# A change to a kernel

A Trainium2 kernel in raw Bass. Each change is traced through the code before it is run; then its result is given, and at the end why.

## The inputs

From the reference program:

~~~python
kernel_name = 'mk_adaln_attn_ffn_d1_seqx_r8_5ad9c4'
~~~

The reference program's inputs, by name, type and shape:

~~~text
x: float32 [128, 32, 256]
cond_2048: float32 [128, 256]
L0_cond_rms_weight: float32 [256]
L0_cond_Wk: float32 [256, 256]
L0_cond_Wo: float32 [256, 256]
L0_cond_ln_gamma: float32 [256]
L0_cond_ln_beta: float32 [256]
L0_attn_W_attn: float32 [256, 768]
L0_attn_b_attn: float32 [768]
L0_attn_W_proj: float32 [256, 256]
L0_attn_b_proj: float32 [256]
L0_cond2_W_ih: float32 [256, 768]
L0_cond2_W_hh: float32 [256, 768]
L0_cond2_b_ih: float32 [768]
L0_cond2_b_hh: float32 [768]
L0_ffn_weight: float32 [256, 256]
L0_ffn_scale_weight: float32 [256]
L0_ffn_bias: float32 [256]
~~~

## The kernel

This version passes the check below. Parts that the changes do not touch are left out, as marked.

~~~python
from contextlib import ExitStack
import numpy as np
import concourse.bass as bass
from concourse import mybir
ALU = mybir.AluOpType
ACT = mybir.ActivationFunctionType
AX_X = mybir.AxisListType.X
F32 = mybir.dt.float32
I32 = mybir.dt.int32
F32R = mybir.dt.float32r
B, S, E = 128, 32, 256
NH, HD = 32, 8
NBLK = 8
P = 128
C = E // P
TB = P // S
GT = 4
GB = GT * TB
NG = B // GB
NT = B // TB
HG = 4
RH = 2
KH = P // RH // 8
NQ = NH // HG
HW = NQ // 2
GC = GT * P
GH = 2
TH = GT // GH
HT = TH * S
VW = NQ * HD
MASKED = -10000.0
EPS = 1e-6
SCALE = float(np.float32(1.0) / np.sqrt(np.float32(HD)))
QUADS = S // 4
CHAINS = ((0,), (1,), (2, 3, 4), (5, 6, 7))
CW = max(len(c) for c in CHAINS)
EARLY = 6
DMA = 16
LO_ROW = 32
MH = LO_ROW + GB
FILL_OFFSET = {("r", 0): 0, ("z", 0): 0, ("r", 1): 1, ("z", 1): 1, ("n", 0): 2, ("n", 1): 3}
V_GAMMA, V_BETA, V_BPROJ, V_FFNB, V_BIH, V_BHH, V_BQ, V_BK, V_BV = 0, 2, 4, 6, 8, 14, 20, 22, 24
NVEC = 26
R_Q, R_RMS, R_FSC = range(3)
NROW = 3
def shape_constants():
    q, k = np.arange(S)[:, None], np.arange(S)[None, :]
    causal = k <= q
    slope = 2.0 ** (-(8.0 / NH))
    fill = np.tile(np.where(causal, 0.0, MASKED - (k - q) * slope), (TB, 1))
    keep = np.tile(causal.astype(np.float32), (TB, 1))
    key = np.tile(np.exp((np.arange(S) - (S - 1)) * slope), P // S)[:, None]
# ... lines 53 to 61 left out
K_ID, K_FILL, K_KEEP, K_KEY, K_MEMBER = 0, P, P + S, P + 2 * S, P + 2 * S + 1
K_SHARE = K_MEMBER + MH
K_HEAD_KEY = K_SHARE + GC
NCONST = K_HEAD_KEY + HG
def adaln_attn_gru_ffn(nc, x_tok, x_feat, cond_t, wkwo, wqkv, wp, wih, whh, wf, vecs, rows, consts, v_dram, out):
    ctx = ExitStack()
    with ctx:
        def sb(name, shape, dt=F32):
            return ctx.enter_context(nc.sbuf_tensor(name, shape, dt))
        def sem(name):
            return ctx.enter_context(nc.semaphore(name))
        xf = sb("xf", [P, C, NG, S, GB])
# ... lines 74 to 89 left out
        wcol = sb("wcol", [P, NG])
        ra = sb("ra", [P, MH])
        share_r = sb("share_r", [P, GC], F32R)
        proj_r = sb("proj_r", [P, E], F32R)
        st = sb("st", [P, GT, 6])
        mv = sb("mv", [P, GT, 2])
        rstd = sb("rstd", [P, GT])
        centre = sb("centre", [P, GT])
        minus_half = sb("minus_half", [P, GT])
        minus_one = sb("minus_one", [P, GT])
        carrier = sb("carrier", [P, 3])
        table_probe = sb("table_probe", [P, 1])
        eps_t = sb("eps_t", [P, GT])
        wqr = sb("wqr", [P, E])
        w_kwo = sb("w_kwo", [P, C, 2 * E])
        w_p, w_f = (sb(n, [P, C, E]) for n in ("w_p", "w_f"))
        w_ih = sb("w_ih", [P, C, 3 * E])
        w_hh = sb("w_hh", [P, C, 3 * E])
        vec = sb("vec", [P, NVEC])
# ... lines 109 to 112 left out
        b_out = sb("b_out", [P, C])
# ... lines 114 to 116 left out
        with ExitStack() as first_group_only:
            w_qkv = first_group_only.enter_context(nc.sbuf_tensor("w_qkv", [P, C, 3 * E], F32))
            kw_ahead = first_group_only.enter_context(nc.sbuf_tensor("kw_ahead", [P, NG + 1, E], F32))
            blkT_odd = first_group_only.enter_context(nc.sbuf_tensor("blkT_odd", [P, C, GB, NBLK], F32))
        w_ih_r = [sb(f"w_ih_r{k}", [P, C, 3 * E], F32R) for k in range(2)]
        w_f_r = [sb(f"w_f_r{k}", [P, C, E], F32R) for k in range(2)]
        with ExitStack() as attention_only:
            kbd = attention_only.enter_context(nc.sbuf_tensor("kbd", [P, C, KH, GC], F32))
            vbd = attention_only.enter_context(nc.sbuf_tensor("vbd", [P, HG + 1, GH, TB, TH * VW], F32))
            qn = attention_only.enter_context(nc.sbuf_tensor("qn", [P, 2, C, GC], F32))
            kn = attention_only.enter_context(nc.sbuf_tensor("kn", [P, C, GC], F32))
            vn = attention_only.enter_context(nc.sbuf_tensor("vn", [P, GH, HG, TH * VW], F32))
            sc = attention_only.enter_context(nc.sbuf_tensor("sc", [P, 2, NH * S], F32))
            pT = attention_only.enter_context(nc.sbuf_tensor("pT", [P, NQ, P], F32))
            xg = attention_only.enter_context(nc.sbuf_tensor("xg", [P, GT, E], F32))
            y = attention_only.enter_context(nc.sbuf_tensor("y", [P, GT, E], F32))
            masked = attention_only.enter_context(nc.sbuf_tensor("masked", [P, NH * S], F32))
# ... lines 134 to 142 left out
        Q_COLS, K_COLS, V_COLS = (slice(m * E, (m + 1) * E) for m in range(3))
# ... lines 144 to 149 left out
        ps_s = ctx.enter_context(nc.psum_tensor("ps_s", [P, 1024], F32))
        ps_t = ctx.enter_context(nc.psum_tensor("ps_t", [P, 1024], F32))
        ps_o = ctx.enter_context(nc.psum_tensor("ps_o", [P, 512], F32))
        ps_m = ctx.enter_context(nc.psum_tensor("ps_m", [P, 512], F32))
        ps_a = ctx.enter_context(nc.psum_tensor("ps_a", [P, 1024], F32))
# ... lines 155 to 160 left out
        l_gru = sem("l_gru")
# ... lines 162 to 217 left out
        sc_out = sem("sc_out")
# ... lines 219 to 221 left out
        pt_mm = sem("pt_mm")
        pt_out = sem("pt_out")
        pv_mm = sem("pv_mm")
        den_inv = sem("den_inv")
        o_norm = sem("o_norm")
        ot_mm = sem("ot_mm")
        ot_out = sem("ot_out")
        x1_mm = sem("x1_mm")
        x1_out = sem("x1_out")
        w_ready = sem("w_ready")
        g_r = sem("g_r")
        g_z = sem("g_z")
        g_n = sem("g_n")
        n_filled = sem("n_filled")
        s_r = sem("s_r")
        s_z = sem("s_z")
        zc_done = sem("zc_done")
        zh_done = sem("zh_done")
        rh_done = sem("rh_done")
# ... lines 241 to 259 left out
        def blkT(k):
            return (blkT_even, blkT_odd)[k % 2]
        def product_bank(k):
            return {0: ps_a[:, 0:512], 1: ps_m[:, :], 2: ps_t[:, 0:512], 3: ps_t[:, 512:1024],
                    4: ps_s[:, 512:1024], 5: ps_m[:, :]}.get(k, ps_a[:, 0:512])
        def block_keys(k):
            return kw_ahead[:, k % 2, :] if k else kw_first[:, 0, :]
        def block_outs(k):
            return kw_ahead[:, k + 1, :] if k else kw_first[:, 1, :]
        def keys_and_outs(k):
            return kw_ahead[:, k % 2:k + 2:k + 1 - k % 2, :] if k else kw_first[:, :, :]
        def x_group(g):
            return x_tok[bass.ds(g * GT, GT), :, :].rearrange("t p e -> p t e")
        def gate_bank(which, m):
            return {"r": ps_s, "z": ps_t, "n": ps_a}[which][:, m * 512:(m + 1) * 512]
        def slot_of(which, m, t):
            return (t - FILL_OFFSET[which, m]) % 4
        def gate_part(which, m, t):
            slot = slot_of(which, m, t)
            return gate_bank(which, m)[:, slot * B:(slot + 1) * B]
        def x_pair(x, c, u):
            return x[:, c, 2 * u * B:(2 * u + 2) * B]
        def step_pair(c, u):
            return xf[:, c, :, 2 * u:2 * u + 2, :].rearrange("p g t b -> p t g b")
        def halves(p):
            def view(a, h):
                return a[:, h * 512:(h + 1) * 512].rearrange("p (h k) -> p h k", k=S)
            return [(h, view(masked, h), view(sc[:, p, :], h), mx[:, p, h * NH // 2:(h + 1) * NH // 2])
                    for h in range(2)]
        @block.sync
        def _(sp):
            def load_x(k):
                sp.dma_start(xf[:, :, k, :, :].rearrange("p c t b -> p c (t b)"), x_feat[k]).then_inc(l_xf[k], DMA)
            load_x(0)
            sp.dma_start(w_kwo[:, :, :], wkwo).then_inc(l_kwo, DMA)
# ... lines 295 to 308 left out
            def load_k(k, half):
                cols = slice(half * TH * P, (half + 1) * TH * P)
                for h in range(KH):
                    sp.dma_start(kbd[h:P:KH, :, h, cols], kn[h:P:KH, :, cols]).then_inc(k_in[half], DMA)
            def save_v(k, half):
                sp.dma_start(v_dram[bass.ds(k, 1), half, :, :, :].rearrange("o h p n -> p (o h) n"),
                             vn[:, half, :, :]).then_inc(v_saved, DMA)
            def load_v(k, half):
                for h in range(HG):
                    sp.dma_start(vbd[32 * h:32 * h + 32, h, half, :, :],
                                 v_dram[bass.ds(k, 1), half, h, :, :].rearrange("o (b s) n -> s (o b) n", b=TB)
                                 ).then_inc(v_in[half], DMA)
# ... lines 321 to 354 left out
            def store(f, m):
                sp.wait_ge(f_out, 4 * C * f + 4 * m + 4)
                sp.dma_start(out[f, :, m, :], ost[:, f % 2, m, :]).then_inc(stored[f % 2][m], DMA)
            def store_last(half):
                f = QUADS - 1
                cols = slice(2 * half * B, (2 * half + 2) * B)
                sp.wait_ge(f_out, 4 * C * f + 4 * half + 4)
                sp.dma_start(out[f, :, :, cols], ost[:, f % 2, :, cols]).then_inc(stored[f % 2][half], DMA)
# ... lines 363 to 371 left out
        def _(pool):
            nc.gpsimd.memset(oT[:, :, :], 0.0).then_inc(warm_zeros, 1)
            nc.gpsimd.memset(minus_half[:, :], -0.5).then_inc(pool_consts, 1)
            nc.gpsimd.memset(minus_one[:, :], -1.0).then_inc(pool_consts, 1)
            nc.gpsimd.memset(eps_t[:, :], EPS).then_inc(pool_consts, 1)
            nc.gpsimd.memset(proj_r[:, :].bitcast(F32), 0.0).then_inc(proj_zero, 1)
            nc.gpsimd.memset(kbd[:, :, :, :], 0.0).then_inc(zeroed, 1)
            pool.wait_ge(pool_consts, 3)
            def inverse_std(k):
                pool.wait_ge(bn_done, 2 * k + 4)
                pool.wait_ge(y_done, GT * k)
                nc.gpsimd.tensor_tensor(rstd[:, :], mv[:, :, 1], eps_t[:, :], ALU.add).then_inc(eps_added, 1)
                nc.gpsimd.tensor_tensor(centre[:, :], mv[:, :, 0], minus_one[:, :], ALU.mult).then_inc(mean_neg, 1)
                pool.wait_ge(eps_added, k + 2)
                nc.gpsimd.tensor_tensor(rstd[:, :], rstd[:, :], minus_half[:, :], ALU.pow).then_inc(std_done, 1)
                pool.wait_ge(mean_neg, k)
                pool.wait_ge(std_done, k + 2)
                nc.gpsimd.tensor_tensor(centre[:, :], centre[:, :], rstd[:, :], ALU.mult).then_inc(centre_done, 1)
            def inverse_std_half(h):
                tiles = slice(h * TH, (h + 1) * TH)
                pool.wait_ge(eps_added, h + 1)
                nc.gpsimd.tensor_tensor(rstd[:, tiles], rstd[:, tiles], minus_half[:, tiles],
                                        ALU.pow).then_inc(std_done, 1)
            def inverse_rms(j):
                cols = slice(CHAINS[j][0], CHAINS[j][-1] + 1)
                pool.wait_ge(c_mean, j + 1)
                nc.gpsimd.tensor_tensor(rinv[:, cols], rinv[:, cols], minus_half[:, 0:len(CHAINS[j])],
                                        ALU.pow).then_inc(c_pow, 1)
            def block_sums(k):
                pool.wait_ge(l_xf[k], DMA)
                if k > 1:
                    pool.wait_ge(kw_mm, k - 1)
                for c in range(C):
                    if k > 1:
                        pool.wait_ge(blk_sum, C * (k - 1) + c + 1)
                    four = xf[:, c, k, :, :].rearrange("p (n a w) b -> p n a w b", a=2, w=2)
                    nc.gpsimd.tensor_tensor(blk_pair[:, c, :, :, :], four[:, :, :, 0, :], four[:, :, :, 1, :],
                                            ALU.add).then_inc(blk_half, 1)
                for c in range(C):
                    pool.wait_ge(blk_half, C * (k - 1) + c + 1)
                    nc.gpsimd.tensor_tensor(blkT(k)[:, c, :, :].rearrange("p b n -> p n b"), blk_pair[:, c, :, 0, :],
                                            blk_pair[:, c, :, 1, :], ALU.add).then_inc(blk_sum, 1)
            def fill_ones():
                ones = vbd[:, HG, :, :, :].rearrange("p f b (n d) -> p (f b n) d", d=HD)
                pool.wait_ge(vbd_zero, 1)
                pool.wait_ge(l_small, 3 * DMA)
                nc.gpsimd.tensor_copy(ones[:, :, 0:HG], head_key.unsqueeze(1).to_broadcast([P, GT * TB * NQ, HG])
                                      ).then_inc(zeroed, 1)
# ... lines 420 to 427 left out
            block_sums(5)
            fill_ones()
            inverse_rms(2)
            inverse_std(1)
            def softmax_shift(n):
                _, kept, shifted, m = halves(n % 2)[1]
                pool.wait_ge(sc_max, 2 * n + 2)
                nc.gpsimd.tensor_tensor(shifted, kept, m.unsqueeze(2).to_broadcast([P, NH // 2, S]),
                                        ALU.subtract).then_inc(sc_sub[1], 1)
            def rest_of_gru_weights(i):
                w, w_r = (w_ih[:, i, :], [r[:, i, :] for r in w_ih_r]) if i < C else (
                    w_f[:, :, :], [r[:, :, :] for r in w_f_r])
                pool.wait_ge(w_hi, i + 1)
                nc.gpsimd.tensor_tensor(w_r[1], w, w_r[0], ALU.subtract).then_inc(w_lo, 1)
            softmax_shift(0)
            for g in range(NG):
                for i in range(GT):
                    n = GT * g + i
                    if i == 0 and g == 2:
                        inverse_rms(3)
                    if n + 1 < NT:
                        softmax_shift(n + 1)
                    if i == 1 and g + EARLY < NG:
                        block_sums(g + EARLY)
                    if i == 2 and g + 2 < NG:
                        inverse_std(g + 2)
                    if g == NG - 2 and i > 0:
                        rest_of_gru_weights(i - 1)
        @block.scalar
        def _(act):
            def copy_out(dst, src):
                return nc.scalar.activation(dst, src, ACT.Copy)
            def cond_out(k):
                act.wait_ge(kw_mm, k + 1)
                if k > 2:
                    act.wait_ge(kw_red, 2 * k - 2)
                copy_out(keys_and_outs(k), product_bank(k).rearrange("p (a e) -> p a e", a=2)).then_inc(kw_out, 1)
            def round_proj(k, bank, first=False):
                act.wait_ge(proj_mm, k + 1)
                if first:
                    act.wait_ge(proj_zero, 1)
                else:
                    act.wait_ge(r_mm, 2 * k)
                copy_out(proj_r[0:MH, :], bank).then_inc(proj_hi, 1)
            def cond_exp(j):
                rows_j = slice(0, len(CHAINS[j]))
                act.wait_ge(c_sub, j + 1)
                nc.scalar.activation(cT[rows_j, :], cT[rows_j, :], ACT.Exp).then_inc(c_exp, 1)
            def normalise_tokens(k, tiles=range(GT)):
                act.wait_ge(std_done, k + 2 if k else tiles[0] // TH + 1)
                act.wait_ge(centre_done, k + 2 if k else tiles[0] // TH + 1)
                for i in tiles:
                    nc.scalar.activation(y[:, i, :], y[:, i, :], ACT.Identity, bias=centre[:, i:i + 1],
                                         scale=rstd[:, i:i + 1]).then_inc(y_done, 1)
            def round_y(k, c):
                act.wait_ge(yt_mm, C * k + c + 1)
                copy_out(yT_r[0][:, c, :], ps_a[:, c * 512:(c + 1) * 512]).then_inc(yt_hi, 1)
            def q_chunk(k, m):
                act.wait_ge(q_mm, C * k + m + 1)
                if m == 0 and k >= 2:
                    act.wait_ge(sc_mm, 2 * GT * (k - 1))
                nc.scalar.activation(qn[:, k % 2, m, :], ps_a[:, m * GC:(m + 1) * GC], ACT.Identity,
                                     bias=bq[:, m:m + 1], scale=SCALE).then_inc(q_out, 1)
            def k_chunk(k, m):
                act.wait_ge(k_mm, C * k + m + 1)
                if m == 0 and k >= 1:
                    for half in range(GH):
                        act.wait_ge(k_in[half], KH * DMA * k)
                nc.scalar.activation(kn[:, m, :], ps_a[:, m * GC:(m + 1) * GC], ACT.Identity,
                                     bias=b_qkv[:, C + m:C + m + 1], scale=1.0).then_inc(k_out, 1)
            def v_half(k, half):
                act.wait_ge(v_mm, 2 * k + half + 1)
                if half == 0:
                    act.wait_ge(v_saved, 2 * DMA * k)
                nc.scalar.activation(vn[:, half, :, :].rearrange("p h (t w) -> p t h w", t=TH),
                                     ps_a[:, half * 512:(half + 1) * 512].rearrange("p (t h w) -> p t h w", t=TH, h=HG),
                                     ACT.Identity, scale=key_factor).then_inc(v_out, 1)
            def softmax_exp(n, p):
                for h in range(2):
                    act.wait_ge(sc_sub[h], n + 1)
                    part = sc[:, p, h * 512:(h + 1) * 512]
                    nc.scalar.activation(part, part, ACT.Exp).then_inc(sc_exp, 1)
            def probs_out(n):
                for h in range(2):
                    act.wait_ge(pt_mm, 2 * n + h + 1)
                    act.wait_ge(pv_mm, n)
                    copy_out(pT[:, h * HW:(h + 1) * HW, :].rearrange("p q n -> p (q n)"),
                             ps_t[:, h * 512:(h + 1) * 512]).then_inc(pt_out, 1)
            def attn_out(n):
                act.wait_ge(ot_mm, n + 1)
                copy_out(oT[:, :, :].rearrange("p c n -> p (c n)"), ps_m[:, 0:E]).then_inc(ot_out, 1)
            def round_weights(cols):
                for c in range(C):
                    nc.scalar.activation(w_qkv_r[0][:, c, cols], w_qkv[:, c, cols], ACT.Identity,
                                         scale=vec[:, V_GAMMA + c:V_GAMMA + c + 1]).then_inc(wqkv_hi, 1)
            act.wait_ge(warm_zeros, 1)
            copy_out(vbd[:, :, :, :, :].rearrange("p f h b n -> p (f h b) n"),
                     oT[:, 0, :].unsqueeze(1).to_broadcast([P, (HG + 1) * GH * TB, TH * VW])).then_inc(vbd_zero, 1)
            cond_out(0)
            act.wait_ge(l_small, 3 * DMA)
# ... lines 528 to 554 left out
            normalise_tokens(1)
            cond_out(5)
            softmax_exp(0, 0)
            def tile_step(g, i):
                n = GT * g + i
                last_group = g + 1 == NG
                if i == 0 and not last_group:
                    round_y(g + 1, 0)
                    round_y(g + 1, 1)
                if n == NT - 1:
                    probs_out(n)
                if n > 0:
                    attn_out(n - 1)
                if n < NT - 1:
                    probs_out(n)
                if i == 0 and not last_group:
                    k_chunk(g + 1, 0)
                if i == 0 and g in (0, 2):
                    cond_exp(2 + g // 2)
                if i == 0 and not last_group:
                    k_chunk(g + 1, 1)
                if i == 1 and not last_group:
                    q_chunk(g + 1, 0)
                    q_chunk(g + 1, 1)
                if i == 1 and g + 2 < NG:
                    round_proj(g + 2, proj_ps)
                if i == 2 and not last_group:
                    v_half(g + 1, 0)
                    v_half(g + 1, 1)
                if i == 3 and g + 2 < NG:
                    normalise_tokens(g + 2)
                if i == 3 and g + EARLY < NG:
                    cond_out(g + EARLY)
                if n + 1 < NT:
                    softmax_exp(n + 1, (n + 1) % 2)
                if g == NG - 2 and i <= C:
                    if i == 0:
                        act.wait_ge(wqkv_lo, 3 * C)
                        act.wait_ge(proj_mm, NG)
                        act.wait_ge(w_ready, 2)
                    if i < C:
                        copy_out(w_ih_r[0][:, i, :], w_ih[:, i, :]).then_inc(w_hi, 1)
                    else:
                        copy_out(w_f_r[0][:, :, :], w_f[:, :, :]).then_inc(w_hi, 1)
# ... lines 599 to 603 left out
            def sigmoid(t, gate):
                dst, mm, done, b0 = {"r": (rg, g_r, s_r, 0), "z": (zg, g_z, s_z, 2)}[gate]
                act.wait_ge(mm, t + 1)
                for c in range(C):
                    nc.scalar.activation(dst[:, c, :], gate_part(gate, c, t), ACT.Sigmoid,
                                         bias=brz[:, b0 + c:b0 + c + 1]).then_inc(done, 1)
            def candidate(t):
                for c in range(C):
                    act.wait_ge(npre_done, C * t + c + 1)
                    nc.scalar.activation(ng[:, c, :], npre[:, c, :], ACT.Tanh).then_inc(n_done, 1)
            def round_state(t):
                f, slot = t // 4, t % 4
                if slot == 0 and f >= 2:
                    act.wait_ge(f_mm, 2 * f - 2)
                act.wait_ge(h_done, C * t + C)
                copy_out(h_r[0][:, f % 2, :, slot * B:(slot + 1) * B], hT[:, t % 2, :, :]).then_inc(h_hi, 1)
            def round_input(u):
                for c in range(C):
                    copy_out(x_pair(x_r[0], c, u).rearrange("p (t g b) -> p t g b", t=2, g=NG), step_pair(c, u)
                             ).then_inc(x_hi, 1)
            act.wait_ge(x1_out, C * (B // TB))
            for u in range(2):
                round_input(u)
# ... lines 627 to 637 left out
        def _(dve):
            dve.wait_ge(l_xf[0], DMA)
            for c in range(C):
                nc.vector.tensor_reduce(blkT(0)[:, c, :, :].rearrange("p b n -> p n b"),
                                        xf[:, c, 0, :, :].rearrange("p (n w) b -> p n b w", w=S // NBLK),
                                        axis=AX_X, op=ALU.add).then_inc(blk_sum, 1)
            dve.wait_ge(l_small, 3 * DMA)
            nc.vector.tensor_tensor(wqr[:, :], row[:, R_Q, :], row[:, R_RMS, :], ALU.mult).then_inc(wq_done, 1)
            def cond_sums(k):
                keys, col = block_keys(k), slice(k, k + 1)
                dve.wait_ge(kw_out, k + 1)
                nc.vector.tensor_tensor_reduce(out=junk[:, 0, :], in0=keys, in1=keys, scale=1.0, scalar=0.0,
                                               op0=ALU.mult, op1=ALU.add, accum_out=ssq[:, col]).then_inc(kw_red, 1)
                nc.vector.tensor_tensor_reduce(out=junk[:, 1, :], in0=keys, in1=wqr[:, :], scale=1.0, scalar=0.0,
                                               op0=ALU.mult, op1=ALU.add, accum_out=dotq[:, col]).then_inc(kw_red, 1)
            def cond_mean(j):
                cols = slice(CHAINS[j][0], CHAINS[j][-1] + 1)
                dve.wait_ge(kw_red, 2 * CHAINS[j][-1] + 2)
                nc.vector.tensor_scalar(rinv[:, cols], ssq[:, cols], 1.0 / E, EPS, ALU.mult, ALU.add).then_inc(c_mean, 1)
            def cond_scores(j):
                cols = slice(CHAINS[j][0], CHAINS[j][-1] + 1)
                dve.wait_ge(c_pow, j + 1)
                nc.vector.tensor_tensor(cs[:, cols], dotq[:, cols], rinv[:, cols], ALU.mult).then_inc(c_dot, 1)
            def chain_rows(j):
                w = len(CHAINS[j])
                return (w, ps_o[0:w, 320:320 + P].rearrange("g (b n) -> g b n", n=NBLK),
                        cT[0:w, :].rearrange("g (b n) -> g b n", n=NBLK), cmx[0:w, :], csum[0:w, :])
            def cond_shift(j):
                w, row_ps, cTv, top, _ = chain_rows(j)
                dve.wait_ge(c_row, j + 1)
                nc.vector.tensor_reduce(top, row_ps, axis=AX_X, op=ALU.max).then_inc(c_max, 1)
                dve.wait_ge(c_max, j + 1)
                nc.vector.tensor_tensor(cTv, row_ps, top.unsqueeze(2).to_broadcast([w, GB, NBLK]),
                                        ALU.subtract).then_inc(c_sub, 1)
# ... lines 672 to 680 left out
            def keep_weights(j):
                dve.wait_ge(c_col, j + 1)
                nc.vector.tensor_copy(wcol[:, CHAINS[j][0]:CHAINS[j][-1] + 1],
                                      ps_o[:, 320 + P:320 + P + len(CHAINS[j])]).then_inc(weights_kept, 1)
            def select_blocks(k):
                if k < 2:
                    dve.wait_ge(c_col, k + 1)
                    weights = ps_o[:, 320 + P:321 + P]
                else:
                    dve.wait_ge(weights_kept, 1 if k < 5 else 2)
                    weights = wcol[:, k:k + 1]
                nc.vector.tensor_scalar(ra[:, :], member, weights, None, ALU.mult).then_inc(ra_ready, 1)
            def rest_of_proj(k, bank):
                dve.wait_ge(proj_hi, k + 1)
                nc.vector.tensor_tensor(proj_r[LO_ROW:MH, :], bank[LO_ROW:MH, :], proj_r[LO_ROW:MH, :],
                                        ALU.subtract).then_inc(proj_lo, 1)
            def add_proj_half(k, h, banks):
                if h == 0:
                    dve.wait_ge(l_xg, DMA * (k + 1))
                    dve.wait_ge(yt_mm, C * k)
                dve.wait_ge(r_mm, 2 * k + h + 1)
                nc.vector.tensor_tensor(y[:, 2 * h:2 * h + 2, :].rearrange("p t e -> p (t e)"),
                                        xg[:, 2 * h:2 * h + 2, :].rearrange("p t e -> p (t e)"),
                                        banks[:, h * 512:(h + 1) * 512], ALU.add).then_inc(z_done, 1)
            def add_proj(k, banks):
                for h in range(2):
                    add_proj_half(k, h, banks)
# ... lines 708 to 721 left out
            def centre_half(h):
                part = slice(h * TH, (h + 1) * TH)
                dve.wait_ge(std_done, h + 1)
                nc.vector.scalar_tensor_tensor(centre[:, part], mv[:, part, 0], -1.0, rstd[:, part],
                                               ALU.mult, ALU.mult).then_inc(centre_done, 1)
            def token_stats(k):
                for i in range(GT):
                    dve.wait_ge(z_done, 2 * k + i // 2 + 1)
                    last = nc.vector.bn_stats(st[:, i, :], y[:, i, :])
                last.then_inc(bn_done, 1)
            def mean_and_variance(k):
                dve.wait_ge(bn_done, 2 * k + 3)
                nc.vector.memset(carrier[:, 2:3], 0.0)
                for i in range(GT):
                    last = nc.vector.bn_aggr(mv[:, i, :], st[:, i, :])
                last.then_inc(bn_done, 1)
            def rest_of_weights(done, cols):
                for c in range(C):
                    dve.wait_ge(wqkv_hi, C * (done - 1) + c + 1)
                    nc.vector.scalar_tensor_tensor(
                        w_qkv_r[1][:, c, cols], w_qkv[:, c, cols], vec[:, V_GAMMA + c:V_GAMMA + c + 1],
                        w_qkv_r[0][:, c, cols], ALU.mult, ALU.subtract).then_inc(wqkv_lo, 1)
            def rest_of_y(k):
                for c in range(C):
                    dve.wait_ge(yt_hi, C * k + c + 1)
                    nc.vector.tensor_tensor(yT_r[1][:, c, :], ps_a[:, c * 512:(c + 1) * 512], yT_r[0][:, c, :],
                                            ALU.subtract).then_inc(yt_lo, 1)
            def all_biases():
                dve.wait_ge(beta_mm, 1)
                nc.vector.tensor_tensor(b_qkv[:, :], shift_ps, vec[:, V_BQ:V_BQ + 3 * C],
                                        ALU.add).then_inc(b_qkv_done, 1)
                dve.wait_ge(b_qkv_done, 1)
                nc.vector.tensor_scalar(bq[:, :], b_qkv[:, 0:C], SCALE, None, ALU.mult).then_inc(w_ready, 1)
# ... lines 755 to 763 left out
            def softmax_max(n, p):
                for h, kept, _, m in halves(p):
                    dve.wait_ge(sc_out, 2 * n + h + 1)
                    nc.vector.tensor_reduce(m, kept, axis=AX_X, op=ALU.max).then_inc(sc_max, 1)
            def softmax_shift(n, p):
                _, kept, shifted, m = halves(p)[0]
                dve.wait_ge(sc_max, 2 * n + 1)
                nc.vector.tensor_tensor(shifted, kept, m.unsqueeze(2).to_broadcast([P, NH // 2, S]),
                                        ALU.subtract).then_inc(sc_sub[0], 1)
            def normalise(n):
                dve.wait_ge(pv_mm, n + 1)
                o5 = ps_o[:, 0:NQ * 40].rearrange("p (q s d) -> p q s d", q=NQ, s=HG + 1)
                nc.vector.reciprocal(rden[:, :].rearrange("p (q s) -> p q s", s=HG),
                                     o5[:, :, HG, 0:HG]).then_inc(den_inv, 1)
                dve.wait_ge(den_inv, n + 1)
                nc.vector.tensor_tensor(
                    on[:, :].rearrange("p (s q d) -> p q s d", q=NQ, s=HG), o5[:, :, 0:HG, :],
                    rden[:, :].rearrange("p (q s) -> p q s", s=HG).unsqueeze(3).to_broadcast([P, NQ, HG, HD]),
                    ALU.mult).then_inc(o_norm, 1)
            def residual(n, g, i):
                dve.wait_ge(x1_mm, n + 1)
                for c in range(C):
                    xs = xf[:, c, bass.ds(g, 1), :, i * TB:(i + 1) * TB].rearrange("p o t b -> p (o b) t")
                    nc.vector.scalar_tensor_tensor(
                        xs, ps_m[:, E + c * P:E + (c + 1) * P].rearrange("p (b t) -> p b t", b=TB),
                        b_out[:, c:c + 1], xs, ALU.add, ALU.add).then_inc(x1_out, 1)
            dve.wait_ge(wq_done, 1)
            cond_sums(0)
# ... lines 792 to 816 left out
            nc.vector.tensor_tensor(b_out[:, :], bias_ps, vec[:, V_BPROJ:V_BPROJ + C],
                                    ALU.add).then_inc(b_out_done, 1)
            rest_of_weights(3, V_COLS)
            rest_of_proj(1, proj_ps_1)
# ... lines 821 to 830 left out
            def gru_constants():
                dve.wait_ge(l_gru, 4 * DMA)
                nc.vector.tensor_tensor(w_f[:, :, :], w_f[:, :, :], row[:, R_FSC, :].unsqueeze(1).to_broadcast([P, C, E]),
                                        ALU.mult).then_inc(w_ready, 1)
                nc.vector.tensor_tensor(brz[:, :], vec[:, V_BIH:V_BIH + 4], vec[:, V_BHH:V_BHH + 4],
                                        ALU.add).then_inc(w_ready, 1)
            def tile_step(g, i):
                n = GT * g + i
                norm_ahead = g + 2 < NG
                if n > 0:
                    normalise(n - 1)
                if i == 0 and g + 5 < NG:
                    cond_sums(g + 5)
                if i == 0 and g == 2:
                    cond_mean(3)
                if i == 1 and g in (0, 2):
                    cond_normalise(2 + g // 2)
                if n + 1 < NT:
                    softmax_mask(n + 1, (n + 1) % 2)
                if i == 0 and g + 1 < NG:
                    rest_of_y(g + 1)
                if norm_ahead and i == 2:
                    add_proj(g + 2, ps_a)
                if i == 0 and g == 2:
                    cond_scores(3)
                if i == 1 and g in (0, 2):
                    keep_weights(2 + g // 2)
                if norm_ahead and i == 1:
                    select_blocks(g + 2)
                if norm_ahead and i == 2:
                    token_stats(g + 2)
                if n + 1 < NT:
                    softmax_max(n + 1, (n + 1) % 2)
                    softmax_shift(n + 1, (n + 1) % 2)
                if i == 0 and g in (0, 2):
                    cond_shift(2 + g // 2)
                if norm_ahead and i == 2:
                    mean_and_variance(g + 2)
                if n > 0:
                    residual(n - 1, (n - 1) // GT, (n - 1) % GT)
                if g == 1 and i == 3:
                    gru_constants()
                if norm_ahead and i == 1:
                    rest_of_proj(g + 2, proj_ps)
            for g in range(NG):
                for i in range(GT):
                    tile_step(g, i)
            normalise(NT - 1)
            residual(NT - 1, NG - 1, GT - 1)
            def state(t):
# ... lines 881 to 884 left out
                for c in range(C):
                    dve.wait_ge(s_r, C * t + c + 1)
                    nc.vector.scalar_tensor_tensor(rg[:, c, :], ps_o[:, c * B:(c + 1) * B],
                                                   vec[:, V_BHH + 4 + c:V_BHH + 5 + c], rg[:, c, :],
                                                   ALU.add, ALU.mult).then_inc(rh_done, 1)
                for c in range(C):
                    dve.wait_ge(rh_done, C * t + c + 1)
                    nc.vector.scalar_tensor_tensor(npre[:, c, :], gate_part("n", c, t),
                                                   vec[:, V_BIH + 4 + c:V_BIH + 5 + c], rg[:, c, :],
                                                   ALU.add, ALU.add).then_inc(npre_done, 1)
                dve.wait_ge(s_z, C * t + C)
                nc.vector.tensor_scalar(zc[:, :, :], zg[:, :, :], -1.0, 1.0, ALU.mult, ALU.add).then_inc(zc_done, 1)
                nc.vector.tensor_tensor(zh[:, :, :], zg[:, :, :], old, ALU.mult).then_inc(zh_done, 1)
                dve.wait_ge(zc_done, t + 1)
# ... lines 899 to 902 left out
                for c in range(C):
                    dve.wait_ge(nz_done, C * t + c + 1)
                    nc.vector.tensor_tensor(new[:, c, :], ng[:, c, :], zh[:, c, :], ALU.add).then_inc(h_done, 1)
            def rest_of_state(t):
                f, part = t // 4, slice(t % 4 * B, (t % 4 + 1) * B)
                dve.wait_ge(h_hi, t + 1)
                nc.vector.tensor_tensor(h_r[1][:, f % 2, :, part], hT[:, t % 2, :, :], h_r[0][:, f % 2, :, part],
                                        ALU.subtract).then_inc(h_lo, 1)
            def rest_of_input(u):
                for c in range(C):
                    dve.wait_ge(x_hi, C * u + c + 1)
                    lo, hi = (x_pair(x, c, u).rearrange("p (t g b) -> p t g b", t=2, g=NG)
                              for x in (x_r[1], x_r[0]))
                    nc.vector.tensor_tensor(lo, step_pair(c, u), hi, ALU.subtract).then_inc(x_lo, 1)
            def emit_step(f, m, e, src):
                nc.vector.scalar_tensor_tensor(
                    ost[:, f % 2, m, e * B:(e + 1) * B].rearrange("p (g b) -> p g b", g=NG),
                    src.rearrange("p (g b) -> p g b", g=NG),
                    vec[:, V_FFNB + m:V_FFNB + m + 1], xf[:, m, :, 4 * f + e, :],
                    ALU.add, ALU.add).then_inc(f_out, 1)
            def emit(f, m):
                if f >= 2:
                    dve.wait_ge(stored[f % 2][m], DMA * (f // 2))
                dve.wait_ge(f_mm, C * f + m + 1)
                for e in range(4):
                    emit_step(f, m, e, ps_m[:, e * B:(e + 1) * B])
# ... lines 929 to 953 left out
        def _(pe):
            def block_product(k, c):
                bank = product_bank(k)
                pe.wait_ge(blk_sum, C * k + c + 1)
                last = nc.tensor.matmul(bank, blkT(k)[:, c, :, :].rearrange("p b n -> p (b n)"), w_kwo[:, c, :],
                                        start=(c == 0), stop=(c == C - 1))
                if c == C - 1:
                    last.then_inc(kw_mm, 1)
            def block_products(k):
                for c in range(C):
                    block_product(k, c)
            def cond_row(j):
                pe.wait_ge(c_dot, j + 1)
                nc.tensor.matmul(ps_o[0:len(CHAINS[j]), 320:320 + P], cs[:, CHAINS[j][0]:CHAINS[j][-1] + 1], ident,
                                 start=True, stop=True).then_inc(c_row, 1)
            def cond_col(j):
                w = len(CHAINS[j])
                pe.wait_ge(c_wt, j + 1)
                nc.tensor.matmul(ps_o[:, 320 + P:320 + P + w], cT[0:w, :], ident[0:w, 0:w],
                                 start=True, stop=True).then_inc(c_col, 1)
            def batch_proj(k, bank):
                pe.wait_ge(kw_out, k + 1)
                pe.wait_ge(ra_ready, k + 1)
                nc.tensor.matmul(bank, ra[:, :], block_outs(k), start=True, stop=True).then_inc(proj_mm, 1)
            def spread_proj(k, banks):
                pe.wait_ge(proj_lo, k + 1)
                for i in range(GT):
                    last = nc.tensor.matmul(banks[:, i * E:(i + 1) * E], share_r[:, i * P:(i + 1) * P],
                                            proj_r[:, :], start=True, stop=True)
                    if i % 2:
                        last.then_inc(r_mm, 1)
# ... lines 985 to 1024 left out
            def project_v(k, h):
                for i in (2 * h, 2 * h + 1):
                    for c in range(C):
                        for a, b in ((0, 0), (1, 0), (0, 1)):
                            last = nc.tensor.matmul(ps_a[:, i * E:(i + 1) * E], yT_r[a][:, c, i * P:(i + 1) * P],
                                                    w_qkv_r[b][:, c, 2 * E:3 * E], start=(a == b == c == 0),
                                                    stop=(b == 1 and c == C - 1))
                last.then_inc(v_mm, 1)
            def norm_shift():
                for part in range(3):
                    for m in range(C):
                        for c in range(C):
                            last = nc.tensor.matmul(shift_ps[:, part * C + m:part * C + m + 1],
                                                    w_qkv[:, c, part * E + m * P:part * E + (m + 1) * P],
                                                    vec[:, V_BETA + c:V_BETA + c + 1], start=(c == 0), stop=(c == C - 1))
                last.then_inc(beta_mm, 1)
            def value_bias():
                pe.wait_ge(b_qkv_done, 1)
                for m in range(C):
                    for c in range(C):
                        last = nc.tensor.matmul(bias_ps[:, m:m + 1], w_p[:, c, m * P:(m + 1) * P],
                                                b_qkv[:, 2 * C + c:2 * C + c + 1], start=(c == 0), stop=(c == C - 1))
                last.then_inc(bv_mm, 1)
            def work_ahead(k, i, h):
# ... lines 1049 to 1055 left out
                elif i == 2:
# ... lines 1057 to 1059 left out
                    project_v(k, h)
            def scores(n, g, i, first=False):
                pe.wait_ge(k_in[i // 2], KH * DMA * (g + 1))
                pe.wait_ge(q_out, C * (g + 1))
                if not first:
                    pe.wait_ge(sc_out, 2 * n)
                for c in range(C):
                    for r in range(RH):
                        rows = slice(r * P // RH, (r + 1) * P // RH)
                        for b in range(TB):
                            cols = slice(i * P + b * S, i * P + (b + 1) * S)
                            out_cols = slice((r * C + c) * KH * S, (r * C + c + 1) * KH * S)
                            last = nc.tensor.matmul(ps_s[b * S:(b + 1) * S, out_cols], qn[rows, g % 2, c, cols],
                                                    kbd[rows, c, :, cols], start=True, stop=True,
                                                    tile_position=(r * P // RH, b * S))
                        if c == C - 1:
                            last.then_inc(sc_mm, 1)
            def transpose_probs(n, p, first=False):
                for h in range(2):
                    pe.wait_ge(sc_exp, 2 * n + h + 1)
                    if not first:
                        pe.wait_ge(pt_out, 2 * n - 1 + h)
                    for q in range(HW):
                        col = (h * HW + q) * P
                        last = nc.tensor.transpose(ps_t[:, col:col + P], sc[:, p, col:col + P], ident)
                    last.then_inc(pt_mm, 1)
            def probs_v(n, g, i):
                pe.wait_ge(v_in[i // 2], HG * DMA * (g + 1))
                pe.wait_ge(pt_out, 2 * n + 2)
                for q in range(NQ):
                    for b in range(TB):
                        col = i % TH * VW + q * HD
                        last = nc.tensor.matmul(
                            ps_o[32 * b:32 * b + 32, q * 40:(q + 1) * 40], pT[:, q, 32 * b:32 * b + 32],
                            vbd[:, :, i // TH, b, col:col + HD],
                            start=True, stop=True, tile_position=(0, 32 * b))
                last.then_inc(pv_mm, 1)
            def transpose_attn(n):
                pe.wait_ge(o_norm, n + 1)
                for c in range(C):
                    last = nc.tensor.transpose(ps_m[:, c * P:(c + 1) * P], on[:, c * P:(c + 1) * P], ident)
                last.then_inc(ot_mm, 1)
            def project_out(n):
                pe.wait_ge(ot_out, n + 1)
                for m in range(C):
                    for c in range(C):
                        last = nc.tensor.matmul(ps_m[:, E + m * P:E + (m + 1) * P], w_p[:, c, m * P:(m + 1) * P],
                                                oT[:, c, :], start=(c == 0), stop=(c == C - 1))
                last.then_inc(x1_mm, 1)
            def keep_warm(products):
                for _ in range(products):
                    nc.tensor.matmul(warm_ps, oT[:, 0, :], oT[:, :, :].rearrange("p c n -> p (c n)"),
                                     start=True, stop=True)
            pe.wait_ge(warm_zeros, 1)
# ... lines 1114 to 1151 left out
            block_products(5)
            def from_state(t, gates, first=False):
                old = hT[:, (t + 1) % 2, :, :]
                for which in gates:
                    done = {"r": g_r, None: g_n, "z": g_z}[which]
                    col = {"r": 0, "z": E, None: 2 * E}[which]
                    for c in range(C):
                        for m in range(C):
                            dst = gate_part(which, m, t) if which else ps_o[:, m * B:(m + 1) * B]
                            last = nc.tensor.matmul(dst, w_hh[:, c, col + m * P:col + (m + 1) * P], old[:, c, :],
                                                    start=c == 0 and (first or (which is None and m == 0)),
                                                    stop=(c == C - 1),
                                                    skip_group_check=True)
                    if not first:
                        last.then_inc(done, 1)
            def tile_step(g, i):
                n = GT * g + i
                last_group, norm_ahead = g + 1 == NG, g + 2 < NG
                if i == 0 and not last_group:
                    transpose_y(g + 1)
                if n + 1 < NT:
                    scores(n + 1, (n + 1) // GT, (n + 1) % GT)
                if n == 1:
                    pe.wait_ge(kw_out, EARLY)
                if n == NT - 1:
                    pe.wait_ge(l_gru, 4 * DMA)
                    pe.wait_ge(sc_out, 2 * NT)
                    from_state(0, ("r",), first=True)
                    transpose_probs(n, n % 2)
                if n > 0:
                    transpose_attn(n - 1)
                if norm_ahead and i == 2:
                    pe.wait_ge(q_out, 2 * g + 4)
                    spread_proj(g + 2, ps_a)
                if n < NT - 1:
                    transpose_probs(n, n % 2, first=(n == 0))
                if i == 1 and g in (0, 2):
                    cond_col(2 + g // 2)
                if n > 0:
                    project_out(n - 1)
                if i == 0 and g in (0, 2):
                    cond_row(2 + g // 2)
                if i < 3 and not last_group:
                    work_ahead(g + 1, i, 0)
                    work_ahead(g + 1, i, 1)
                if g + EARLY < NG and i == 3:
                    pe.wait_ge(v_out, 2 * g + 4)
                    block_products(g + EARLY)
                if norm_ahead and i == 1:
                    pe.wait_ge(q_out, 2 * g + 3)
                    batch_proj(g + 2, proj_ps)
                if i == 0 and g in (0, 2):
                    pe.wait_ge(c_sub, 3 + g // 2)
                probs_v(n, g, i)
            for g in range(NG):
                for i in range(GT):
                    tile_step(g, i)
            transpose_attn(NT - 1)
            project_out(NT - 1)
            def exact_product(dst, w_r, col, rhs_r, first=True):
                for c in range(C):
                    for a, b in ((0, 0), (0, 1), (1, 0)):
                        last = nc.tensor.matmul(dst, w_r[a][:, c, col:col + P], rhs_r[b][:, c, :],
                                                start=first, stop=(c == C - 1 and a == 1), skip_group_check=True)
                        first = False
                return last
            GATE_COL = {"r": 0, "z": E, "n": 2 * E}
            def last_in_bank(gate, m, t):
                last = t
                while last + 1 < S and slot_of(gate, m, last + 1) != 0:
                    last += 1
                return last
            def from_input_exactly(gate, t):
                for m in range(C):
                    for c in range(C):
                        last = nc.tensor.matmul(
                            gate_part(gate, m, t).rearrange("p (g b) -> p g b", g=NG),
                            w_ih[:, c, GATE_COL[gate] + m * P:GATE_COL[gate] + (m + 1) * P], xf[:, c, :, t, :],
                            start=False, stop=(c == C - 1), skip_group_check=True)
                return last
            def from_input(gate, m, t, read):
                last = last_in_bank(gate, m, t)
                slots = slice(slot_of(gate, m, t) * B, (slot_of(gate, m, last) + 1) * B)
                pe.wait_ge(x_lo, C * (last // 2 + 1))
                if read is not None:
                    pe.wait_ge(*read)
                return exact_product(gate_bank(gate, m)[:, slots], w_ih_r, GATE_COL[gate] + m * P,
                                     [x[:, :, t * B:(last + 1) * B] for x in x_r])
            def ffn(f, m):
                pe.wait_ge(h_lo, 4 * f + 4)
                if C * f + m > 0:
                    pe.wait_ge(f_out, 4 * (C * f + m))
                exact_product(ps_m[:, :], w_f_r, m * P, [h[:, f % 2, :, :] for h in h_r]).then_inc(f_mm, 1)
            def ffn_last(half, bank):
                f = QUADS - 1
                cols = slice(2 * half * B, (2 * half + 2) * B)
                pe.wait_ge(h_lo, 4 * f + 2 * half + 2)
                for m in range(C):
                    last = exact_product(bank[:, 2 * m * B:(2 * m + 2) * B], w_f_r, m * P,
                                         [h[:, f % 2, :, cols] for h in h_r], first=(m == 0))
                last.then_inc(f_mm, 1)
# ... lines 1253 to 1293 left out
def kernel(x, cond_2048, L0_cond_rms_weight, L0_cond_Wk, L0_cond_Wo, L0_cond_ln_gamma, L0_cond_ln_beta,
# ... lines 1295 to 1301 left out
    def chunks(w):
        return w.reshape(C, P, -1).transpose(1, 0, 2)
    def qk_cols(w):
        return w.reshape(-1, RH, C, KH, HD).transpose(0, 2, 1, 4, 3).reshape(-1, E)
    def v_cols(w):
        return w.reshape(-1, NQ, HG, HD).transpose(0, 2, 1, 3).reshape(-1, E)
    def feature(v):
        return v.reshape(-1, P).T
# ... lines 1310 to 1330 left out
    for name, v in ins.items():
        v = np.ascontiguousarray(v)
        arrays["in_" + name] = v
        args.append(nc.dram_tensor("in_" + name, v.shape, mybir.dt.from_np(v.dtype), kind="ExternalInput").ap())
    out = nc.dram_tensor("out_feat", (QUADS, P, C, 4 * B), F32, kind="ExternalOutput").ap()
    v_dram = nc.dram_tensor("v_dram", (NG, GH, HG, P, TH * VW), F32, kind="Internal").ap()
# ... lines 1337 to 1341 left out
~~~

## The check

Each version is built for the chip and then run in the instruction-level simulator with its race detector on. The run must end, and the outputs must be finite and agree with the reference within bounds. A version can fail by a data race, a semaphore race, a deadlock, NaN or inf, wrong values, a read of memory that it has not written, or a refusal by the build. The simulator fills memory that was never written with NaN and refuses most reads of bytes that still belong to an earlier tile.

## Change 1, to the kernel above

~~~diff
--- before.py
+++ after.py
@@ -35,6 +35,7 @@
 CHAINS = ((0,), (1,), (2, 3, 4), (5, 6, 7))
 CW = max(len(c) for c in CHAINS)
 EARLY = 6
+BY_POOL = range(NT - GT, NT - 1)
 DMA = 16
 LO_ROW = 32
 MH = LO_ROW + GB
@@ -96,6 +97,7 @@
         rstd = sb("rstd", [P, GT])
         centre = sb("centre", [P, GT])
         minus_half = sb("minus_half", [P, GT])
+        xo = sb("xo", [P, C, P])
         minus_one = sb("minus_one", [P, GT])
         carrier = sb("carrier", [P, 3])
         table_probe = sb("table_probe", [P, 1])
@@ -228,6 +230,7 @@
         ot_out = sem("ot_out")
         x1_mm = sem("x1_mm")
         x1_out = sem("x1_out")
+        xo_out = sem("xo_out")
         w_ready = sem("w_ready")
         g_r = sem("g_r")
         g_z = sem("g_z")
@@ -434,6 +437,12 @@
                 pool.wait_ge(sc_max, 2 * n + 2)
                 nc.gpsimd.tensor_tensor(shifted, kept, m.unsqueeze(2).to_broadcast([P, NH // 2, S]),
                                         ALU.subtract).then_inc(sc_sub[1], 1)
+            def residual(n, g, i):
+                for c in range(C):
+                    pool.wait_ge(xo_out, C * (n - BY_POOL[0]) + c + 1)
+                    xs = xf[:, c, bass.ds(g, 1), :, i * TB:(i + 1) * TB].rearrange("p o t b -> p (o b) t")
+                    nc.gpsimd.tensor_tensor(xs, xo[:, c, :].rearrange("p (b t) -> p b t", b=TB), xs,
+                                            ALU.add).then_inc(x1_out, 1)
             def rest_of_gru_weights(i):
                 w, w_r = (w_ih[:, i, :], [r[:, i, :] for r in w_ih_r]) if i < C else (
                     w_f[:, :, :], [r[:, :, :] for r in w_f_r])
@@ -447,6 +456,8 @@
                         inverse_rms(3)
                     if n + 1 < NT:
                         softmax_shift(n + 1)
+                    if n - 1 in BY_POOL:
+                        residual(n - 1, (n - 1) // GT, (n - 1) % GT)
                     if i == 1 and g + EARLY < NG:
                         block_sums(g + EARLY)
                     if i == 2 and g + 2 < NG:
@@ -513,6 +524,13 @@
                     act.wait_ge(pv_mm, n)
                     copy_out(pT[:, h * HW:(h + 1) * HW, :].rearrange("p q n -> p (q n)"),
                              ps_t[:, h * 512:(h + 1) * 512]).then_inc(pt_out, 1)
+            def projection_out(n):
+                act.wait_ge(x1_mm, n + 1)
+                if n > BY_POOL[0]:
+                    act.wait_ge(x1_out, C * n)
+                for c in range(C):
+                    nc.scalar.activation(xo[:, c, :], ps_m[:, E + c * P:E + (c + 1) * P], ACT.Identity,
+                                         bias=b_out[:, c:c + 1], scale=1.0).then_inc(xo_out, 1)
             def attn_out(n):
                 act.wait_ge(ot_mm, n + 1)
                 copy_out(oT[:, :, :].rearrange("p c n -> p (c n)"), ps_m[:, 0:E]).then_inc(ot_out, 1)
@@ -561,12 +579,9 @@
                 if i == 0 and not last_group:
                     round_y(g + 1, 0)
                     round_y(g + 1, 1)
-                if n == NT - 1:
-                    probs_out(n)
                 if n > 0:
                     attn_out(n - 1)
-                if n < NT - 1:
-                    probs_out(n)
+                probs_out(n)
                 if i == 0 and not last_group:
                     k_chunk(g + 1, 0)
                 if i == 0 and g in (0, 2):
@@ -585,6 +600,8 @@
                     normalise_tokens(g + 2)
                 if i == 3 and g + EARLY < NG:
                     cond_out(g + EARLY)
+                if n - 1 in BY_POOL:
+                    projection_out(n - 1)
                 if n + 1 < NT:
                     softmax_exp(n + 1, (n + 1) % 2)
                 if g == NG - 2 and i <= C:
@@ -866,7 +883,7 @@
                     cond_shift(2 + g // 2)
                 if norm_ahead and i == 2:
                     mean_and_variance(g + 2)
-                if n > 0:
+                if n > 0 and n - 1 not in BY_POOL:
                     residual(n - 1, (n - 1) // GT, (n - 1) % GT)
                 if g == 1 and i == 3:
                     gru_constants()
@@ -1096,6 +1113,8 @@
                 last.then_inc(pv_mm, 1)
             def transpose_attn(n):
                 pe.wait_ge(o_norm, n + 1)
+                if n - 1 in BY_POOL:
+                    pe.wait_ge(xo_out, C * (n - BY_POOL[0]))
                 for c in range(C):
                     last = nc.tensor.transpose(ps_m[:, c * P:(c + 1) * P], on[:, c * P:(c + 1) * P], ident)
                 last.then_inc(ot_mm, 1)
@@ -1173,18 +1192,12 @@
                     scores(n + 1, (n + 1) // GT, (n + 1) % GT)
                 if n == 1:
                     pe.wait_ge(kw_out, EARLY)
-                if n == NT - 1:
-                    pe.wait_ge(l_gru, 4 * DMA)
-                    pe.wait_ge(sc_out, 2 * NT)
-                    from_state(0, ("r",), first=True)
-                    transpose_probs(n, n % 2)
                 if n > 0:
                     transpose_attn(n - 1)
                 if norm_ahead and i == 2:
                     pe.wait_ge(q_out, 2 * g + 4)
                     spread_proj(g + 2, ps_a)
-                if n < NT - 1:
-                    transpose_probs(n, n % 2, first=(n == 0))
+                transpose_probs(n, n % 2, first=(n == 0))
                 if i == 1 and g in (0, 2):
                     cond_col(2 + g // 2)
                 if n > 0:
@@ -1203,6 +1216,10 @@
                 if i == 0 and g in (0, 2):
                     pe.wait_ge(c_sub, 3 + g // 2)
                 probs_v(n, g, i)
+                if n == NT - 1:
+                    pe.wait_ge(l_gru, 4 * DMA)
+                    pe.wait_ge(sc_out, 2 * NT)
+                    from_state(0, ("r",), first=True)
             for g in range(NG):
                 for i in range(GT):
                     tile_step(g, i)
~~~

### Trace

1. Hunks in diff order.
 - `BY_POOL = range(NT - GT, NT - 1)`: GB = 16, NG = 8, NT = 32, so tiles 28, 29, 30.
 - New SBUF `xo` [P, 2, 128] F32, 1024 B per partition. New semaphore `xo_out`.
 - Pool: `residual` reads `xo`, updates `xf`, increments `x1_out`; it runs at n = 29, 30, 31, at n = 29 and 30 after `softmax_shift(n + 1)`.
 - Scalar: `projection_out` reads `ps_m` columns 256..511 and `b_out`, writes `xo`, increments `xo_out`. `probs_out(31)` now follows `attn_out(30)`.
 - Vector: skips residuals 28, 29, 30.
 - Tensor: `transpose_attn` gains a wait on `xo_out`. `from_state(0, ("r",))` and its two waits move after `probs_v(31)`; `transpose_probs(31)` takes the ordinary place.

2. `xo` space and name. Growth is 1 KiB; declarations are left out, so no total can be formed. `xo` is outside the `attention_only` and `first_group_only` stacks, so no later tensor shares its bytes. The first writer is `projection_out(28)`, and the first reader waits on `xo_out` >= 1.

3. Operand legality. The Pool add reads `xo` and `xf` and writes `xf`, all SBUF; the Trainium skill's PSUM page bars that engine from PSUM only. Scalar reads PSUM and writes F32 to SBUF with a [P, 1] bias, which is legal. Shapes: `xo[:, c, :]` as (b t) is 4 x 32; `xs` is (1·4) x 32. They match. The sum is (psum + b_out) + x, the same order as before.

4. Does Scalar see `b_out` written? Vector writes it before its tile loop. `projection_out(28)` waits `x1_mm` >= 29, which follows `ot_out` >= 29, `ot_mm`, then `o_norm` >= 29 from Vector tile 29. The write lies far behind that increment in Vector's queue, with many waited operations between. Ordered.

5. `ps_m` is one bank. Can Tensor write it while Scalar reads? Tile 29: `project_out(28)` gives `x1_mm` 29, and Scalar reads into `xo`, giving `xo_out` 1, 2. The next Tensor write to `ps_m` is `transpose_attn(29)` in tile 30, with n - 1 = 28 in `BY_POOL`: it waits `xo_out` >= 2. For n = 30 it waits 4, for n = 31 it waits 6. Each equals the full read of the previous tile. `transpose_attn(28)` has no new wait (27 is not in the range), but `o_norm` >= 29 is posted by Vector after `residual(27)` in tile 28. Closed for Tensor.

6. Scalar against Vector on `ps_m`: Vector last reads at residual 27, then at 31. `attn_out(28)` waits `ot_mm` 29, behind `o_norm` 29 and so behind residual 27. Residual 31 waits `x1_mm` >= 32; its chain includes `transpose_attn(31)`, hence `xo_out` >= 6, so Scalar's last `projection_out` is finished. `attn_out(31)` is before `project_out(31)` by `ot_out` 32. No pair overlaps.

7. `xo` reuse. `projection_out(29)` waits `x1_out` >= 58. Vector supplied 2 x 28 = 56 (residuals 0..27), Pool residual 28 supplies 57 and 58. For n = 30 the wait is 60, after residual 29. Both halves are then read. Pool waits: n = 28 on 1, 2; n = 29 on 3, 4; n = 30 on 5, 6. Counts agree.

8. Can a different increment meet 58 or 60? Vector's residual 27 precedes Pool's first increment through `o_norm` 29, then `x1_mm` 29, then `xo_out` 1. Vector's residual 31 increments only after `xo_out` >= 6, which Scalar posts after its wait for 60. So neither wait can be met early. Pool residual 30 and Vector residual 31 are mutually unordered, taking 61..64 in any order. The printed consumer, `act.wait_ge(x1_out, C * (B // TB))`, needs 64, every increment there is, so order does not matter. Waits on lines left out are not visible.

9. `xf` bytes. Pool residual 30 writes group 7, b = 8..11; Vector residual 31 writes b = 12..15. The address spans interleave but no element is shared. The kernel likewise has strided reads of `vbd` half 0, whose span over f covers half 1. Group 7 was loaded under `l_xf[7]`, which Pool waited on in `block_sums(7)`. Later Scalar reads follow 64, and `rest_of_input` follows `x_hi`. Closed on printed lines.

10. Is there a cycle? Tensor tile 30 at `transpose_attn(29)` needs `xo_out` 2 from Scalar tile 29, which needs `x1_mm` 29 from Tensor tile 29. Scalar tile 29 first does `probs_out(29)`, needing `pt_mm` 60 and `pv_mm` 29, both issued before. Scalar tile 30 at `projection_out(29)` needs `x1_out` 58: Pool at n = 29 first does `softmax_shift(30)`, needing `sc_max` 62 from Vector tile 29, which needs `scores(30)` in Tensor tile 29. Scalar tile 31 needs 60: Pool at n = 30 needs `softmax_max(31)` from Vector tile 30 and `xo_out` 4 from Scalar tile 30. Each edge points backwards. Pool at n = 31 does no shift and waits for 5, 6.

11. The moved block at tile 31. Tensor: `transpose_attn(30)` waits `o_norm` 31 and `xo_out` 4; `transpose_probs(31)` waits `sc_exp` 63, 64 and `pt_out` 61, 62; then `project_out(30)` and `probs_v(31)`. Scalar: `attn_out(30)`, then `probs_out(31)`, then `projection_out(30)`. The same order on both sides, as for tiles 1..30. `from_state` keeps `l_gru` and `sc_out` >= 64, so `ps_s` scores have been read by then; it writes slot 0 of the two `ps_s` banks, with `start` at c = 0 in each, and touches neither `ps_m` nor `ps_o`. It still precedes the tail. Closed.

12. Did removed Vector residuals order anything else? `sc` of parity p: shift n + 1 in Vector tile n follows `pv_mm` n through `normalise(n - 1)`, behind `transpose_probs(n - 1)`. `on` is rewritten by `normalise(n)` after `pv_mm` n + 1, behind `transpose_attn(n - 1)`. `masked` rests on `softmax_mask`, left out; residual n - 2 never reached `softmax_shift(n)`, so it was not the guard there. Nothing printed depended on them.

13. Weighing. The riskiest new access is Scalar's read of `ps_m` beside the next transpose, closed by `pe.wait_ge(xo_out, C * (n - BY_POOL[0]))`. Second is the shared `x1_out`, closed by the chain to 60 and the full count 64. Remaining doubt is unseen tail waits on `x1_out` and the space total. The forecast is a pass.

Verdict before the run: it passes the check (chance of passing: 83 in 100).

### Result

The version passed the check. It also gave the right result on a Trainium2 chip.

## Why change 1 passed

A near version failed with a data race:

~~~text
PsumBankConflict: PSUM bank conflict (core 0): PE WRITE(ps_m) and the earlier DVE READ(ps_m) both use PSUM bank 5, partitions 0-31, and nothing orders them: the earlier instruction is DVE instruction #547 and engine PE is only synchronized with DVE instructions through #545.
[cut]
~~~

From that version to this one (the hunks that bear on the fault; 9 others are left out):

~~~diff
--- before.py
+++ after.py
@@ -514,4 +525,11 @@
                     copy_out(pT[:, h * HW:(h + 1) * HW, :].rearrange("p q n -> p (q n)"),
                              ps_t[:, h * 512:(h + 1) * 512]).then_inc(pt_out, 1)
+            def projection_out(n):
+                act.wait_ge(x1_mm, n + 1)
+                if n > BY_POOL[0]:
+                    act.wait_ge(x1_out, C * n)
+                for c in range(C):
+                    nc.scalar.activation(xo[:, c, :], ps_m[:, E + c * P:E + (c + 1) * P], ACT.Identity,
+                                         bias=b_out[:, c:c + 1], scale=1.0).then_inc(xo_out, 1)
             def attn_out(n):
                 act.wait_ge(ot_mm, n + 1)
@@ -586,4 +601,6 @@
                 if i == 3 and g + EARLY < NG:
                     cond_out(g + EARLY)
+                if n - 1 in BY_POOL:
+                    projection_out(n - 1)
                 if n + 1 < NT:
                     softmax_exp(n + 1, (n + 1) % 2)
@@ -840,6 +857,4 @@
                 if n > 0:
                     normalise(n - 1)
-                if n == NT - 1:
-                    residual(n - 2, (n - 2) // GT, (n - 2) % GT)
                 if i == 0 and g + 5 < NG:
                     cond_sums(g + 5)
@@ -869,5 +884,5 @@
                 if norm_ahead and i == 2:
                     mean_and_variance(g + 2)
-                if n > 0 and n != NT - 2:
+                if n > 0 and n - 1 not in BY_POOL:
                     residual(n - 1, (n - 1) // GT, (n - 1) % GT)
                 if g == 1 and i == 3:
@@ -1099,4 +1114,6 @@
             def transpose_attn(n):
                 pe.wait_ge(o_norm, n + 1)
+                if n - 1 in BY_POOL:
+                    pe.wait_ge(xo_out, C * (n - BY_POOL[0]))
                 for c in range(C):
                     last = nc.tensor.transpose(ps_m[:, c * P:(c + 1) * P], on[:, c * P:(c + 1) * P], ident)
@@ -1104,6 +1121,4 @@
             def project_out(n):
                 pe.wait_ge(ot_out, n + 1)
-                if n == NT - 2:
-                    pe.wait_ge(x1_out, C * n)
                 for m in range(C):
                     for c in range(C):
~~~

The place that could break most easily is `ps_m`, one bank. `transpose_attn(n)` writes columns 0 to 255 while the previous tile's projection is still read from columns 256 up. The Trainium skill's PSUM page gives the rule: two engines on one bank and quadrant collide even at disjoint columns.

For tiles up to 27, Vector's `residual(n - 1)` comes before `normalise(n)`, so the `o_norm` wait covers the read. For tiles 28 to 30 the read is Scalar's `projection_out`. `pe.wait_ge(xo_out, C * (n - BY_POOL[0]))` holds the next transpose until counts 2, 4 and 6, which are complete reads.

The near version delayed residual 29 into tile 31, behind `normalise(30)`. There `o_norm` 31 no longer covered it. Its wait `pe.wait_ge(x1_out, C * n)` stood in `project_out(30)`, after `transpose_attn(30)` had already written the bank. The message reports a PE write to `ps_m` against the earlier DVE read #547, with PE synchronized only through #545. Likely #545 is the `o_norm` multiply of `normalise(30)` and #547 the second instruction of residual 29. The message does not name the source lines.

The trace in hindsight. The forecast was right. Step 5 decided it: it found the bank shared by the transpose and the previous projection, and the waits 2, 4 and 6 recount correctly. Steps 7, 8 and 10 close the `xo` reuse, the shared `x1_out` and the cycle question with correct counts.

Step 11 is false where it says `from_state` "writes slot 0 of the two `ps_s` banks". `slot_of("r", 1, 0)` is (0 - 1) % 4 = 3, so m = 0 uses slot 0 and m = 1 uses slot 3. The `sc_out` wait for 64 still covers both.

The pass settles the space doubt of steps 2 and 13, and for this run the unseen tail waits on `x1_out`. Step 12 left `softmax_mask` open, as it said. Step 9 says "Closed on printed lines" but does not name the Tensor reads of `xf` in `from_input_exactly`, whose callers and waits are not printed.

To carry over. When the read of a PSUM bank is moved to another engine or later in a queue, check that the next TensorE write to any column of that bank waits on that read, and that the wait stands before the first such write.
